# A change to a kernel

A Trainium2 kernel in raw Bass. Each change is traced through the code before it is run; then its result is given, and at the end why.

## The kernel

This version passes the check below. Parts that the changes do not touch are left out, as marked.

~~~python
from contextlib import ExitStack
import numpy as np
import concourse.bass as bass
from concourse import mybir
F32 = mybir.dt.float32
BF16 = mybir.dt.bfloat16
F16 = mybir.dt.float16
I32 = mybir.dt.int32
ALU = mybir.AluOpType
ACT = mybir.ActivationFunctionType
AX = mybir.AxisListType.X
ENG = mybir.EngineType
P = 128
D = 64
HEADS = 4
HD = D // HEADS
K = 5
SLOTS = 5
SPLIT = 3
ROW = SPLIT * D
PAIRS = -(-K // 2)
CH = 7
SUBS = 5
# ... lines 24 to 30 stand in the diff
EPS = 1e-5
def program(nc, x, edges, dst, W1l, b1, W1r, W2l, b2, W2r, Wq, bq, Wk, bk, We, be, Wv, bv, edge_attr, out):
    N = x.shape[0]
    E = dst.shape[0]
    NB = -(-N // P)
    FULL = N // P
    REST = N - FULL * P
    GE = P * K
    G = E // GE
    TURNS = G // SLOTS
    BIG = TURNS // SUBS
    RING = SUBS * SLOTS
# ... lines 43 to 45 left out
    GC = TURNS
    GS = G - GC
    SUM_RING = SUBS * SUM_SLOTS
    ROWS = SUBS * W
    HALF = NB // 2
# ... lines 51 to 54 left out
    h_rows = nc.dram_tensor("h_rows", (NB * P, D), F32, kind="Internal").ap()
# ... lines 56 to 59 left out
    with ExitStack() as ctx:
# ... lines 61 to 64 left out
        def sem(name):
            return ctx.enter_context(nc.semaphore(name))
# ... lines 67 to 69 left out
        node_q = sb("node_q", [P, NB, ROW], BF16)
        degree = sb("degree", [P, NB], F32)
        src_ids = sb("src_ids", [P, RING, K], I32)
# ... lines 73 to 78 stand in the diff
        attr = sums_space[:, 0:at].rearrange("p (i f) -> p i f", i=EE_A)
        edge_space = sb("edge_space", [P, max(tiles_b, SLOTS) * K * D], F32)
        ee_out = (sums_space[:, at:at + tiles_a * K * D].rearrange("p (i f) -> p i f", i=tiles_a),
                  edge_space[:, 0:tiles_b * K * D].rearrange("p (i f) -> p i f", i=tiles_b))
        at += tiles_a * K * D
        counts = sums_space[:, at:at + NB * ROWS].rearrange("p (b r) -> p b r", b=NB)
        many = sums_space[:, at:at + NB * W]
        many16 = sums_space[:, at + NB * W:at + 3 * NB * W // 2].bitcast(F16)
        assert at + NB * ROWS <= NB * ROW // 2
        ee_in = edge_space[:, 0:SLOTS * K * D].rearrange("p (u k f) -> p u k f", u=SLOTS, k=K)
        hot = sb("hot", [P, SLOTS, K, P], BF16)
# ... lines 90 to 95 left out
        clipped = sb("clipped", [P, K * HEADS], F32)
        message = sb("message", [P, SLOTS, K, D], F32)
# ... lines 98 to 109 stand in the diff
            assert spare_at[0] <= SLOTS * K * D
            part = late[:, spare_at[0] - count:spare_at[0]]
            return part if dt == F32 else part.bitcast(dt)
        place, pair, offset, beyond = (spare(SUBS * K) for _ in range(4))
        place_i, block_i, ring_src = (spare(SUBS * K, I32) for _ in range(3))
# ... lines 115 to 117 left out
        rows = spare(D + 1)
        at = EE_A * 2 * PAIRS * D + tiles_a * K * D + NB * ROWS
# ... lines 120 to 123 left out
        at = SLOTS * K * P
# ... lines 125 to 165 left out
        at = 3 * (G + 1)
        irow = later[:, at:at + 4 * G].bitcast(I32).rearrange("p (m g) -> p m g", m=4)
        at += 4 * G
        before = later[:, at:at + G + 1].bitcast(I32)
# ... lines 170 to 172 left out
        before_s = later[:, at:at + GS + 1].bitcast(I32)
# ... lines 174 to 179 left out
        assert at + 2 * GC <= NB * 2 * D
        table = sb("table", [1, G + 8], I32)
        tables = attention_space[0:1].bitcast(I32)
        sum_table, counted_table = tables[:, 0:GS + 8], tables[:, GS + 8:GS + 8 + GC]
        assert GS + 8 + GC <= K * P // 2 + K * D
        ps_sum = psum("ps_sum", [P, 512])
        ps_t = psum("ps_t", [P, 1024])
        ps_e = psum("ps_e", [P, 512])
        ps_hot32 = psum("ps_hot32", [P, 512])
        ps_hot = ps_hot32[:].bitcast(BF16)
# ... lines 190 to 196 stand in the diff
        ps_counts = (ps_kv[:, 0:HALF * W], ps_kv[:, 512:512 + HALF * W])
        ps_windows = (ps_kv[:, 0:SUBS * (D + 1)].rearrange("p (s f) -> p s f", s=SUBS),
# ... lines 199 to 201 left out
        assert W * NB >= P
# ... lines 203 to 205 left out
        assert CH * P <= 896
        HALVES = ((0, 4), (4, CH))
        kvq_parts = [(0, 2, ps_kv[:, 0:512]), (2, 2, ps_kv[:, 512:1024]), (4, 2, ps_e[:]), (6, 1, ps_hot32[:])]
        assert sum(count for _, count, _ in kvq_parts) == CH
# ... lines 210 to 219 left out
        def two_use(kind, c, half):
            at = two_order.index((kind, c, half))
            first, end = HALVES[half]
# ... lines 223 to 242 left out
        def hold(engine):
            engine.nop(nofuse=True)
        class Pass:
            def __init__(self, name):
                self.got = [sem(f"{name}_got{u}") for u in range(SLOTS)]
# ... lines 248 to 253 stand in the diff
                    self.rows, self.row_hot, self.row_summed = (sem(f"{name}_{n}") for n in ("rows", "row_hot", "row_summed"))
                    self.o_got, self.o_hot, self.o_summed, self.o_added, self.o_step = (
# ... lines 256 to 262 stand in the diff
                    self.query = sem("att_query")
                    self.scored = sem("att_scored")
# ... lines 265 to 267 left out
        class Stage:
            def __init__(self, name, layer=False, table=False, norm=False):
# ... lines 270 to 274 left out
                if norm:
                    self.totalled, self.spread = sem(f"{name}_totalled"), sem(f"{name}_spread")
# ... lines 277 to 280 left out
        class Extra:
            def __init__(self):
                self.hot, self.hot_t, self.hot_c = sem("x_hot"), sem("x_hot_t"), sem("x_hot_c")
                self.query = sem("x_query")
                self.hot32, self.summed, self.added = sem("x_hot32"), sem("x_summed"), sem("x_added")
        sum_x, sum_h, att, extra = Pass("sx"), Pass("sh"), Pass("att"), Extra()
# ... lines 287 to 292 left out
        h_rows_v = h_rows.rearrange("(b p) f -> p b f", p=P)
# ... lines 294 to 297 left out
        def counted_words(engine, turn, n):
            _, words = nc.values_load_multi_w_load_instructions(
                counted_table[0:1, bass.ds(turn, n)],
# ... lines 301 to 320 stand in the diff
                b, 0, NB - 1, skip_runtime_bounds_check_because="blocks come from destinations below N, by the table")
        def over_features(a):
            return a.rearrange("p (i o) -> p i o", o=1).to_broadcast([P, CH, D])
        @block.sync
        def _(sp):
            first_sources = PARTS[0][1] * SUM_SLOTS
            sp.dma_start(src_ids[:, 0:first_sources, :], edges_v[:, GC:GC + first_sources, 0:K]).then_inc(ids_in, 16)
            dst_v = dst.rearrange("(q r e) -> q r e", q=TURNS, r=SLOTS)
            for first, end in ((0, WIDE), (WIDE, TURNS)):
                sp.dma_start(dst_all[first:end], dst_v[first:end]).then_inc(dst_landed, 16)
            for i, w in enumerate((W1l, W1r, W2l, W2r, Wk, Wv, Wq, We, We)):
                sp.dma_start(w_in[:, i, :], w).then_inc(w_landed, 16)
            for i, b in enumerate((bk, bv, bq)):
                sp.dma_start(wkvq[D:D + 1, i * D:(i + 1) * D], b.rearrange("(o d) -> o d", o=1)).then_inc(w_landed, 16)
            sp.dma_start(be_row[:, 0, :], be.rearrange("(o d) -> o d", o=1)).then_inc(w_landed, 16)
            for i, b in enumerate((b1, b2)):
                sp.dma_start(bias[:, i, :], b.rearrange("(o d) -> o d", o=1).to_broadcast([P, D])).then_inc(w_landed, 16)
            sp.wait_ge(be_ready, 1)
            sp.dma_start(be_dram.rearrange("s d -> (s d)").rearrange("(o f) -> o f", o=1), be_split[:].rearrange("o s d -> o (s d)")).then_inc(be_stored, 16)
            def store_rows(d, view, tile, parts):
                with sp.Fori(0, CHUNKS) as c:
                    sp.wait_ge(d.ready, c * parts + parts)
                    sp.dma_start(view[:, bass.ds(c * CH, CH), :], tile[:, bass.ds(c * CH, CH), :]).then_inc(d.stored, 16)
            def load_sources(part, ring, landed, slots, first_group):
                sp.wait_ge(ids_in, 16 * landed)
                first, end = PARTS[part]
                sp.dma_start(src_ids[:, first * slots:end * slots, :],
                             edges_v[:, bass.ds(ring * (SUBS * slots) + (first_group + first * slots), (end - first) * slots), 0:K]).then_inc(ids_in, 16)
            def load_destinations(first, count):
                sp.dma_start(dst_ids[:, bass.ds(first * K, count * K)].rearrange("p (g k) -> p g k", g=count),
                             edges_v[:, bass.ds(first, count), K:2 * K]).then_inc(dst_in, 16)
            def load_edges(ring, rings):
                load_destinations(ring * SUM_RING + GC, rings * SUM_RING)
                load_destinations(ring * SUBS, rings * SUBS)
                sp.dma_start(counted_src[:, bass.ds(ring * (SUBS * K), rings * SUBS * K)].rearrange("p (g k) -> p g k", g=rings * SUBS),
                             edges_v[:, bass.ds(ring * SUBS, rings * SUBS), 0:K]).then_inc(dst_in, 16)
            def load_attr(e, per):
                sp.dma_start(attr[:, 0:per, 0:K * D], attr_v[:, bass.ds(e, per), :]).then_inc(attr_in, 16)
            def feed_sums(p, phase, first_e, per):
                def refill(j, T, ring, rings, following, sources):
                    if following:
                        e = first_e + (T * SUBS + j + 1) * per
                        sp.wait_ge(ee_turned, e)
# ... lines 364 to 370 stand in the diff
                    sp.wait_ge(ee_turned, first_e)
                load_attr(first_e, per)
                with sp.Fori(0, BIG - 2) as T:
                    if not phase:
                        sp.wait_ge(dst_in, T * (16 * 3) + 16 * 3)
# ... lines 376 to 378 left out
                if not phase:
                    sp.wait_ge(dst_in, 16 * 3 * (BIG - 1))
                    sp.dma_start(dst_ids[:, G * K:].rearrange("p (g k) -> p g k", g=AHEAD), edges_v[:, 0:AHEAD, K:2 * K]).then_inc(dst_in, 16)
# ... lines 382 to 387 left out
            def feed_attention(p):
                sp.wait_ge(ee_stored, 16 * 2 * BIG * len(PARTS))
                def products(t):
                    for part, (first, end) in enumerate(PARTS):
                        sp.wait_ge(p.message, t * SLOTS + end)
                        sp.dma_start(ee_in[:, first:end].rearrange("p u k f -> p u (k f)"),
                                     ee_v[:, bass.ds(t * SLOTS + first, end - first), :]).then_inc(p.ee[part], 16)
# ... lines 395 to 403 left out
            sp.wait_ge(be_stored, 16)
            for i in range(2 * PAIRS):
                sp.dma_start(be_parts[0:SPLIT, i, :], be_dram).then_inc(be_landed, 16)
# ... lines 407 to 413 left out
            with sp.Fori(0, CHUNKS - 1) as c:
                sp.wait_ge(d_end.normed, c + 1)
                sp.dma_start(out_full[:, bass.ds(c * CH, CH), :], node_x[:, bass.ds(c * CH, CH), D:2 * D]).then_inc(d_end.stored, 16)
            sp.wait_ge(d_end.normed, CHUNKS)
            sp.dma_start(out_full[:, (CHUNKS - 1) * CH:FULL, :], node_x[:, (CHUNKS - 1) * CH:FULL, D:2 * D]).then_inc(d_end.stored, 16)
            sp.dma_start(out[FULL * P:N, :], node_x[0:REST, FULL, D:2 * D]).then_inc(d_end.stored, 16)
            sp.wait_ge(d_end.stored, 16 * (CHUNKS + 1))
        @block.gpsimd
        def _(pool):
# ... lines 423 to 434 left out
            def gather(p, through, phase, table_rows, into, width):
                def row_gather(into_slot, ids, got):
                    nc.gpsimd.indirect_dma_start(
                        out=into_slot, out_offset=None, in_=table_rows, in_offset=bass.IndirectOffsetOnAxis(ap=ids, axis=0),
                    ).then_inc(got, 16)
                def beyond_windows(T, j):
                    skipped, _, _, some = counted_words(ENG.Pool, T * SUBS + j, 1)[0]
                    with pool.If(some):
                        pool.wait_ge(p.number, T * NUMBERS + NUMBERS)
# ... lines 444 to 450 stand in the diff
                            if j == first:
# ... lines 452 to 458 stand in the diff
                                if first_slots_free and at == min(beyond_at):
# ... lines 460 to 466 stand in the diff
                elif phase:
                    with pool.Fori(0, BIG) as T:
                        ring(T, False, SUM_SLOTS)
                else:
                    ring(0, True, SUM_SLOTS)
                    with pool.Fori(1, BIG) as T:
                        ring(T, False, SUM_SLOTS)
# ... lines 474 to 477 left out
            def split_queries(c):
                raw, rest = raw_queries[:, c % 2], raw_queries[:, 2]
                into = node_q[:, c * CH:(c + 1) * CH, :]
                pool.wait_ge(d_kvq.read, c + 1)
                nc.gpsimd.tensor_copy(into[:, :, 0:D], raw).then_inc(split_step, 1)
                pool.wait_ge(split_step, 3 * c + 1)
                nc.gpsimd.tensor_tensor(rest, raw, into[:, :, 0:D], ALU.subtract).then_inc(split_step, 1)
                pool.wait_ge(split_step, 3 * c + 2)
                nc.gpsimd.tensor_copy(into[:, :, D:2 * D], rest).then_inc(split_step, 1)
# ... lines 487 to 495 stand in the diff
                    split_queries(c - 1)
            split_queries(CHUNKS - 1)
            pool.wait_ge(d_kvq.stored, 16 * CHUNKS)
            gather(att, att.message, 2, kv_rows, kv, 2 * D)
# ... lines 500 to 502 left out
        def _(pe):
# ... lines 504 to 510 left out
            last.then_inc(wT, 1)
            pe.wait_ge(w_ready, 1)
            pe.wait_ge(windows_ready, 1)
# ... lines 514 to 520 stand in the diff
                pe.wait_ge(attr_in, landed)
                pe.wait_ge(ee_copied, e + 1)
                for pair in range(PAIRS):
                    tp = nc.tensor.transpose(ps_t[:, pair * P:(pair + 1) * P], attr[:, i, pair * P:(pair + 1) * P], ident[:])
                tp.then_inc(ee_turned, 1)
            def edge_products(e):
                pe.wait_ge(ee_copied, e + 2)
                nc.tensor.matmul(ps_e[:, 0:PAIRS * P], ones16[:], be_parts[:].rearrange("p i d -> p (i d)"), start=True, stop=False)
                for pair in range(PAIRS):
                    mm = nc.tensor.matmul(ps_e[:, pair * P:(pair + 1) * P], attrT[:, pair, :], we2[:],
                                          start=False, stop=(pair == PAIRS - 1))
                mm.then_inc(ee_made, 1)
            def sum_pairs(p, phase, first_e, per, nodes, width, rows_there, there):
                assert per < SUM_SLOTS
                def count_tile(T, s, k):
                    i = T * (SUBS * K) + (s * K + k)
                    if k == 0:
                        pe.wait_ge(p.copied, T * SUBS + s + 1)
                    pe.wait_ge(p.pair_hot, i + 1)
                    for half, bank in enumerate(ps_counts):
                        mm = nc.tensor.matmul(bank, place_hot[:, k, :], pair_hot[:, k, half * HALF * W:(half + 1) * HALF * W],
                                              start=(k == 0), stop=(k == K - 1))
                    mm.then_inc(p.counted, 1)
                def count_rows(T, first, end):
                    if first == 0:
                        pe.wait_ge(p.copied, T * SUBS + SUBS + 1)
                        pe.wait_ge(rows_there, there)
                    for b in range(first, end):
                        mm = nc.tensor.matmul(ps_rows[:, 0:width], counts[:, b, :], nodes[:, b, D:D + width],
# ... lines 550 to 556 stand in the diff
                            mm = nc.tensor.matmul(to[:, s, 0:width], one_hots[0:ROWS, s, :], rows[0:ROWS, 0:width], start=True, stop=True)
                    mm.then_inc(p.row_summed, 1)
                def sum_beyond(T, s):
                    skipped, _, _, some = counted_words(ENG.PE, T * SUBS + s, 1)[0]
                    with pe.If(some):
                        pe.wait_ge(p.o_got, skipped * (16 * K) + 16 * K)
                        hold(pe)
                        with pe.Fori(0, NB) as b:
                            n = skipped * NB + b
# ... lines 566 to 591 stand in the diff
                                sum_beyond(T, beyond_at[at])
                            if at in blocks_at:
                                count_rows(T, *blocks_at[at])
                            e = first_e + t * per + u
                            if 0 < u <= per:
# ... lines 597 to 603 stand in the diff
                tp.then_inc(done, 1)
            def layer_one(d):
                def turn(c):
                    pe.wait_ge(d.meant, c + 1)
                    for half, (first, end, bank) in enumerate(one_banks[c % 2]):
                        if c >= 2:
                            pe.wait_ge(d.copied, 2 * (c - 2) + half + 1)
                        turn_blocks(node_x, c, first, end, bank, d.turned)
                def multiply(c):
                    to = one_products[c % 2]
# ... lines 614 to 616 left out
                    for i in range(CH):
                        mm = nc.tensor.matmul(to[:, i * D:(i + 1) * D], turned_rows[c % 2][:, i, :], w1[:], start=True, stop=True)
                    mm.then_inc(d.product, 1)
# ... lines 620 to 624 left out
            def layer_two(d, kvq):
                def turn(kind, c):
# ... lines 627 to 630 left out
                    for half, (first, end) in enumerate(HALVES):
                        at, bank = two_use(kind, c, half)
# ... lines 633 to 638 left out
                def multiply(c):
                    pe.wait_ge(d.copied, two_use("rows", c, 1)[0] + 1)
                    if c > 0:
                        pe.wait_ge(d.read, c)
                    for i in range(CH):
                        mm = nc.tensor.matmul(ps_q[:, i * D:(i + 1) * D], stageT[:, i, :], w2[:], start=True, stop=True)
                    mm.then_inc(d.product, 1)
                def keys_values_queries(c):
# ... lines 647 to 651 left out
                    for first, count, to in kvq_parts:
                        for i in range(count):
                            mm = nc.tensor.matmul(to[:, i * 3 * D:(i + 1) * 3 * D], stage[0:D + 1, first + i, :], wkvq[:],
                                                  start=True, stop=True)
                    mm.then_inc(kvq.product, 1)
# ... lines 657 to 673 left out
            def query_rows(to, turned, block_rows):
                for k in range(K):
                    for s in range(SPLIT):
                        mm = nc.tensor.matmul(to[:, k * D:(k + 1) * D], turned[:, k, :], block_rows[:, s * D:(s + 1) * D],
# ... lines 678 to 684 left out
            def sum_messages(to, one_hots, messages, done):
                for k in range(K):
                    mm = nc.tensor.matmul(to, one_hots[:, k, :], messages[:, k, :], start=(k == 0), stop=(k == K - 1))
                mm.then_inc(done, 1)
            def extra_queries(p, x, word, u):
                before, first, more = word
# ... lines 691 to 700 left out
            def extra_sums(x, word, u):
                before, first, more = word
# ... lines 703 to 706 left out
            def attend(p, x):
# ... lines 708 to 710 left out
                with pe.Fori(0, TURNS) as t:
                    words = group_words(ENG.PE, t, 1, SLOTS + 2)
# ... lines 713 to 732 left out
        def _(act):
# ... lines 734 to 754 left out
            def layer_two(d, kvq):
                def copy_part(kind, c):
                    for half, (first, end) in enumerate(HALVES):
                        at, bank = two_use(kind, c, half)
# ... lines 759 to 831 left out
            def extra_copies(word):
                before, first, more = word
# ... lines 834 to 842 left out
            words = group_words(ENG.Activation, 0, 0, 1)
# ... lines 844 to 847 left out
            with act.Fori(0, TURNS) as t:
                words = group_words(ENG.Activation, t, 0, SLOTS + 1)
# ... lines 850 to 864 left out
        def _(dve):
# ... lines 866 to 874 left out
            v.engine_nop().then_inc(att.scored, 1)
            for s in (ee_copied, ee_made, sum_x.x_added, sum_h.x_added):
                v.engine_nop().then_inc(s, 1)
# ... lines 878 to 885 stand in the diff
                    v.engine_nop().then_inc(one, 1)
            for _ in range(SLOTS - 1):
                v.engine_nop().then_inc(att.message, 1)
            v.memset(node_x[:, FULL, :], 0.0).then_inc(consts, 1)
# ... lines 890 to 896 stand in the diff
            v.memset(ones16[:], 1.0)
            v.memset(zeros16[:], 0.0)
            v.memset(be_parts[:], 0.0)
            st.link(v.memset(table[:], 0))
# ... lines 901 to 910 left out
            v.tensor_tensor(span[:, 1, :], span[:, 1, :], span[:, 4, :], ALU.bitwise_or).then_inc(span_ready, 1)
# ... lines 912 to 926 left out
            v.engine_nop().then_inc(w_ready, 1)
# ... lines 928 to 934 left out
            v.memset(sum_table, 0)
# ... lines 936 to 938 left out
            st.link(v.tensor_single_scalar(crow_i[:, 0, :], irow[:, 2, 0:GC], P - 1, ALU.bitwise_and))
            v.tensor_copy(window_row[:, 1, :], crow_i[:, 0, :])
            v.tensor_copy(window_row[:, 0, :], irow[:, 2, 0:GC]).then_inc(windows_ready, 1)
# ... lines 942 to 949 stand in the diff
            v.tensor_scalar(crow[:, 3, 0:GC], crow[:, 2, 0:GC], 1.0, float(NB - 1), ALU.add, ALU.min)
            st.link(v.tensor_tensor_scan(crow[:, 1, 1:GC + 1], srow[:, 0, 0:GC], crow[:, 0, 0:GC], 0.0, ALU.mult, ALU.add))
            st.link(v.scalar_tensor_tensor(crow[:, 4, 0:GC], crow[:, 1, 0:GC], float(1 << 15), crow[:, 0, 0:GC], ALU.mult, ALU.add))
            st.link(v.scalar_tensor_tensor(crow[:, 5, 0:GC], crow[:, 3, 0:GC], float(1 << 8), crow[:, 4, 0:GC], ALU.mult, ALU.add))
            st.link(v.scalar_tensor_tensor(crow[:, 6, 0:GC], crow[:, 2, 0:GC], 2.0, crow[:, 5, 0:GC], ALU.mult, ALU.add))
            v.tensor_copy(counted_table[:, 0:GC], crow[:, 6, 0:GC])
            st.link(v.tensor_copy(srow[:, 1, 0:G], irow[:, 0, :]))
            st.link(v.tensor_tensor_scan(srow[:, 2, 1:G + 1], srow[:, 0, 0:G], srow[:, 1, 0:G], 0.0, ALU.mult, ALU.add))
            st.link(v.tensor_copy(before, srow[:, 2, :]))
            v.tensor_copy(table[:, G + 1:G + 2], before[:, G:G + 1])
            v.tensor_tensor(table[:, 1:G + 1], before[:, 0:G], irow[:, 1, :], ALU.bitwise_or)
            dve.wait_ge(windows_spread, 1)
            v.tensor_copy(window, ps_e[:, 0:2 * GC].rearrange("p (m g) -> p m g", m=2)).then_inc(table_ready, 1)
# ... lines 963 to 967 left out
            def add_rows(b, sums, nodes, count_edges):
                if count_edges:
                    v.tensor_tensor(degree[:, bass.ds(b, 1)], degree[:, bass.ds(b, 1)], sums[:, D:D + 1], ALU.add)
                return v.tensor_tensor(nodes[:, bass.ds(b, 1), 0:D], nodes[:, bass.ds(b, 1), 0:D],
                                       sums[:, 0:D].rearrange("p (o f) -> p o f", o=1), ALU.add)
            def sum_one_hots(g, b, into, ready):
                v.scalar_tensor_tensor(into, dst_ids[:, bass.ds((g + GC) * K, K)].rearrange("p (k o) -> p k o", o=1).to_broadcast([P, K, P]),
                                       base[:, bass.ds(b, 1)], sum_columns.rearrange("p (o n) -> p o n", o=1).to_broadcast([P, K, P]),
                                       ALU.subtract, ALU.is_equal).then_inc(ready, 1)
# ... lines 977 to 997 left out
            def beyond_window(p, T, s, nodes, count_edges):
                skipped, _, _, some = counted_words(ENG.DVE, T * SUBS + s, 1)[0]
                with dve.If(some):
                    v.tensor_scalar(outside[:, 0, :], pair[:, s * K:(s + 1) * K], 4096.0, -1e6, ALU.is_lt, ALU.mult).then_inc(p.o_step, 1)
                    dve.wait_ge(p.o_step, skipped * 2 + 1)
                    v.tensor_tensor(outside[:, 1, :], outside[:, 0, :], dst_ids[:, bass.ds(T * (SUBS * K) + s * K, K)], ALU.add).then_inc(p.o_step, 1)
                    dve.wait_ge(p.o_step, skipped * 2 + 2)
                    hold(dve)
                    with dve.Fori(0, NB) as b:
                        n = skipped * NB + b
                        v.scalar_tensor_tensor(sum_hot_x, outside[:, 1, :].rearrange("p (k o) -> p k o", o=1).to_broadcast([P, K, P]),
                                               base[:, bass.ds(b, 1)], sum_columns.rearrange("p (o n) -> p o n", o=1).to_broadcast([P, K, P]),
                                               ALU.subtract, ALU.is_equal).then_inc(p.o_hot, 1)
                        dve.wait_ge(p.o_summed, n + 1)
                        add_rows(b, ps_further, nodes, count_edges).then_inc(p.o_added, 1)
                        dve.wait_ge(p.o_added, n + 2)
# ... lines 1014 to 1060 stand in the diff
                        hold(dve)
                        v.tensor_copy(node_h[:, bass.ds(T * ZEROED, ZEROED), 0:D], zero[:].rearrange("p (b f) -> p b f", b=1).to_broadcast([P, ZEROED, D]))
                        sum_ring(p, T, nodes, count_edges)
                    v.memset(node_h[:, (BIG - 1) * ZEROED:NB, 0:D], 0.0)
                    dve.wait_ge(dst_in, 16 * 3 * (BIG - 1) + 16)
                    sum_ring(p, BIG - 1, nodes, count_edges)
# ... lines 1067 to 1072 stand in the diff
            def centre(c, d):
                z = node_x[:, c * CH:(c + 1) * CH, D:2 * D]
                v.tensor_reduce(total[:, c % 2], z, AX, ALU.add).then_inc(d.totalled, 1)
                dve.wait_ge(d.totalled, c + 1)
                v.scalar_tensor_tensor(z, over_features(total[:, c % 2]), -1.0 / D, z, ALU.mult, ALU.add).then_inc(d.centred, 1)
            def variance(c, d, squared):
                of = var[:, c * CH:(c + 1) * CH]
                dve.wait_ge(d.squared, c + 1)
                v.tensor_reduce(of, squared, AX, ALU.add).then_inc(d.spread, 1)
                dve.wait_ge(d.spread, c + 1)
                v.tensor_scalar(of, of, 1.0 / D, EPS, ALU.mult, ALU.add).then_inc(d.var, 1)
            def inverse_root(c, d):
                dve.wait_ge(d.std, c + 1)
                of = std[:, c * CH:(c + 1) * CH]
                v.reciprocal(of, of).then_inc(d.rooted, 1)
            def products_in(bank):
# ... lines 1089 to 1096 stand in the diff
            for c in range(CHUNKS):
                mean(c, d_one, node_x)
# ... lines 1099 to 1102 left out
                dve.wait_ge(d_one.read, c + 1)
                v.tensor_scalar_max(h, h, 0.0).then_inc(d_one.ready, 1)
# ... lines 1105 to 1112 stand in the diff
                    dve.wait_ge(split_done, c - 1)
                for i, (first, count, part) in enumerate(kvq_parts):
# ... lines 1115 to 1120 left out
            for c in range(CHUNKS):
                z = node_x[:, c * CH:(c + 1) * CH, D:2 * D]
                dve.wait_ge(d_two.product, c + 1)
                v.tensor_tensor(z, z, products_in(ps_q), ALU.add).then_inc(d_two.read, 1)
# ... lines 1125 to 1152 left out
            def add_sums(b, sums):
                nodes = node_x[:, bass.ds(block_at(b), 1), D:2 * D]
                return v.tensor_tensor(nodes, nodes, sums.rearrange("p (o f) -> p o f", o=1), ALU.add)
            def extra_hots(word, g):
                before, first, more = word
# ... lines 1158 to 1163 left out
            def extra_sums(word, g):
                before, first, more = word
                with dve.If(more):
                    with dve.Fori(0, more) as j:
# ... lines 1168 to 1170 left out
                        dve.wait_ge(x.added, n + 1)
                        dve.wait_ge(x.summed, n + 1)
                        add_sums(b, ps_extra[:, 0:D]).then_inc(x.added, 1)
            words = group_words(ENG.DVE, 0, 0, 2)
# ... lines 1175 to 1177 left out
            with dve.Fori(0, TURNS) as t:
                words = group_words(ENG.DVE, t, 1, SLOTS + 3)
# ... lines 1180 to 1197 left out
            word = group_words(ENG.DVE, TURNS, 1, 1)[0]
# ... lines 1199 to 1204 left out
            word = group_words(ENG.DVE, TURNS, 0, 1)[0]
# ... lines 1206 to 1216 left out
def kernel(**inputs):
    import concourse.bacc as bacc
    from concourse.bass_utils import run_bass_kernel_spmd as run
    E = inputs["src"].shape[0]
# ... lines 1221 to 1228 left out
    for n, a in arrays.items():
        a = np.ascontiguousarray(a)
        feeds[f"in_{n}"] = a
        args.append(nc.dram_tensor(f"in_{n}", a.shape, mybir.dt.from_np(a.dtype), kind="ExternalInput").ap())
    shape = tuple(np.asarray(inputs["x"]).shape)
    args.append(nc.dram_tensor("out_0", shape, F32, kind="ExternalOutput").ap())
# ... lines 1235 to 1237 left out
~~~

## The check

Each version is built for the chip and then run in the instruction-level simulator with its race detector on. The run must end, and the outputs must be finite and agree with the reference within bounds. A version can fail by a data race, a semaphore race, a deadlock, NaN or inf, wrong values, a read of memory that it has not written, or a refusal by the build. The simulator fills memory that was never written with NaN and refuses most reads of bytes that still belong to an earlier tile.

## Change 1, to the kernel above

~~~diff
--- before.py
+++ after.py
@@ -24,7 +24,8 @@
 EE_A, EE_B = 3, 2
 AHEAD = 2
 SUM_SLOTS = SLOTS - 1
-HOTS = SUM_SLOTS - AHEAD
+BEHIND = 2
+FREE = SLOTS - 1
 W = 10
 NUMBERS = 4
 PARTS = ((0, 3), (3, 5))
@@ -73,6 +74,8 @@
         dst_ids = sb("dst_ids", [P, (G + AHEAD) * K], I32)
         counted_src = sb("counted_src", [P, GC * K], I32)
         kv = sb("kv", [P, SLOTS, K, 2 * D], F32)
+        kv_space = kv[:].rearrange("p u k f -> p (u k f)")
+        sum_rows = kv_space[:, 0:(SLOTS + 1) * K * (D + 1)].rearrange("p (u k f) -> p u k f", u=SLOTS + 1, k=K)
         tiles_a, tiles_b = ((end - first) * EE_A for first, end in PARTS)
         sums_space = node_q[:].rearrange("p b f -> p (b f)").bitcast(F32)
         at = EE_A * 2 * PAIRS * D
@@ -98,12 +101,13 @@
         def as_hots(tile, first):
             return tile[:, first:first + K * P].rearrange("p (k n) -> p k n", k=K)
         early, late = hot[:].rearrange("p u k n -> p (u k n)").bitcast(F32), message[:].rearrange("p u k d -> p (u k d)")
-        sum_hot = (as_hots(early, 0), as_hots(early, K * P))
-        sum_hot_x = as_hots(late, K * P)
-        row_hots = (as_hots(late, 0), sum_hot_x)
+        sum_hot = (as_hots(early, 0), as_hots(early, K * P), as_hots(late, 0), as_hots(late, K * P))
+        sum_hot_x = as_hots(kv_space, (SLOTS + 1) * K * (D + 1))
+        assert (SLOTS + 1) * K * (D + 1) + K * P <= SLOTS * K * 2 * D
         place_hot = early[:, 2 * K * P:].bitcast(BF16).rearrange("p (k n) -> p k n", k=K)
         between = sb("between", [P, K * NB * W // 2], F32)
         pair_hot = between[:].bitcast(BF16).rearrange("p (k n) -> p k n", k=K)
+        row_hots = (as_hots(between, 0), as_hots(between, K * P))
         spare_at = [2 * K * P]
         def spare(count, dt=F32):
             spare_at[0] += count
@@ -190,7 +194,7 @@
         ps_q = psum("ps_q", [P, 512])
         ps_kv = psum("ps_kv", [P, 1024])
         ps_query = (ps_q, ps_kv[:, 512:1024], ps_q, ps_kv[:, 512:1024], ps_e)
-        ps_main = (ps_sum, ps_q)
+        ps_main = [bank[:, half * (D + 1):(half + 1) * (D + 1)] for bank in (ps_sum, ps_q) for half in range(2)]
         ps_extra = ps_kv[:, 0:512]
         ps_further = ps_hot32[:, 0:D + 1]
         ps_rows = ps_kv[0:ROWS, 0:D + 1]
@@ -248,6 +252,7 @@
                 self.hot = sem(f"{name}_hot")
                 self.summed = sem(f"{name}_summed")
                 self.step = sem(f"{name}_step")
+                self.added = sem(f"{name}_added")
                 if name != "att":
                     self.x_hot, self.x_summed, self.x_added = (sem(f"{name}_x_{n}") for n in ("hot", "summed", "added"))
                     self.pair_hot, self.counted, self.copied = (sem(f"{name}_{n}") for n in ("pair_hot", "counted", "copied"))
@@ -256,7 +261,6 @@
                         sem(f"{name}_o_{n}") for n in ("got", "hot", "summed", "added", "step"))
                     self.number = sem(f"{name}_number")
                 else:
-                    self.added = sem("att_added")
                     self.ee = [sem(f"att_ee{i}") for i in range(len(PARTS))]
                     self.hot_t = sem("att_hot_t")
                     self.hot_c = sem("att_hot_c")
@@ -301,20 +305,26 @@
                 engines=[engine], min_val=0, max_val=2**31 - 1,
                 skip_runtime_bounds_check_because="any word is one of the table's, which are not negative")
             return [((w >> 15) & 127, (w >> 8) & 127, (w >> 1) & 127, w & 1) for w in words]
-        def group_words(engine, turn, ahead, n, of=table, slots=SLOTS):
+        def sum_words(engine, turn, ahead, n):
             _, words = nc.values_load_multi_w_load_instructions(
-                of[0:1, bass.ds(turn * slots + (1 - ahead), n)],
+                sum_table[0:1, bass.ds(turn * SUM_SLOTS + (BEHIND + 1 - ahead), n)],
+                engines=[engine], min_val=0, max_val=2**31 - 1,
+                skip_runtime_bounds_check_because="any word is one of the table's, which are not negative")
+            return [(w & 65535, (w >> 16) & 127, w >> 23) for w in words]
+        def group_words(engine, turn, ahead, n):
+            _, words = nc.values_load_multi_w_load_instructions(
+                table[0:1, bass.ds(turn * SLOTS + (1 - ahead), n)],
                 engines=[engine], min_val=0, max_val=2**31 - 1,
                 skip_runtime_bounds_check_because="any word is one of the table's, which are not negative")
             return [(w & 65535, (w >> 16) & 127, w >> 23) for w in words]
         tiles_at = {}
         for s in range(SUBS):
             for k in range(K):
-                tiles_at.setdefault(3 * s + k // 2, []).append((s, k))
-        copied_at = {3 * s + 2: s for s in range(SUBS)}
-        beyond_at = {3 * s + SUM_SLOTS: s for s in range(SUBS)}
-        first_rows = 3 * SUBS
-        spread = SUM_RING - first_rows
+                tiles_at.setdefault(3 * s + (1 if k < 2 else 2), []).append((s, k))
+        copied_at = {3 * s + 4: s for s in range(SUBS)}
+        beyond_at = {3 * s + SLOTS: s for s in range(SUBS)}
+        first_rows = 3 * SUBS + 1
+        spread = SUM_RING - 1 - first_rows
         blocks_at = {first_rows + i: (i * NB // spread, (i + 1) * NB // spread) for i in range(spread)}
         def block_at(b):
             return nc.s_assert_within(
@@ -364,7 +374,7 @@
                         load_attr(e, per)
                     for part, (_, end) in enumerate(PARTS):
                         if j + 1 == end:
-                            sp.wait_ge(p.hot, (T * SUBS + end) * SUM_SLOTS + 2 + HOTS)
+                            sp.wait_ge(p.summed, (T * SUBS + end) * SUM_SLOTS + FREE)
                             if sources:
                                 load_sources(part, ring, 2 * (phase * BIG + rings) + part, SUM_SLOTS, GC)
                 if phase:
@@ -444,7 +454,7 @@
                         pool.wait_ge(p.o_added, skipped * NB + 1)
                         hold(pool)
                         for k in range(K):
-                            row_gather(into[:, SUM_SLOTS, k, 0:width], ring_src[:, j * K + k:j * K + k + 1], p.o_got)
+                            row_gather(into[:, SLOTS, k, 0:width], ring_src[:, j * K + k:j * K + k + 1], p.o_got)
                 def ring(T, first_slots_free, slots):
                     for j in range(SUBS):
                         for part, (first, _) in enumerate(PARTS):
@@ -452,7 +462,7 @@
                                 pool.wait_ge(ids_in, T * (16 * len(PARTS)) + 16 * (phase * BIG * len(PARTS) + part + 1))
                         for u in range(slots):
                             at = j * slots + u
-                            if not (first_slots_free and j == 0):
+                            if not (first_slots_free and at < SLOTS):
                                 pool.wait_ge(through, T * (SUBS * slots) + at + 1)
                                 hold(pool)
                             if phase < 2 and at in beyond_at:
@@ -460,7 +470,7 @@
                                     pool.wait_ge(table_ready, 1)
                                 beyond_windows(T, beyond_at[at])
                             for k in range(K):
-                                row_gather(into[:, u, k, 0:width], src_ids[:, at, k:k + 1], p.got[u])
+                                row_gather(into[:, at % SLOTS, k, 0:width], src_ids[:, at, k:k + 1], p.got[at % SLOTS])
                 if phase == 2:
                     with pool.Fori(0, BIG) as T:
                         ring(T, False, SLOTS)
@@ -487,9 +497,9 @@
                 pool.wait_ge(split_step, 3 * c + 3)
                 nc.gpsimd.tensor_tensor(into[:, :, 2 * D:], rest, into[:, :, D:2 * D], ALU.subtract).then_inc(split_done, 1)
                 pool.wait_ge(split_done, c + 1)
-            gather(sum_x, sum_x.hot, 0, x, kv, D)
+            gather(sum_x, sum_x.summed, 0, x, sum_rows, D)
             pool.wait_ge(d_one.stored, 16 * CHUNKS)
-            gather(sum_h, sum_h.hot, 1, h_rows, kv, D)
+            gather(sum_h, sum_h.summed, 1, h_rows, sum_rows, D)
             for c in range(CHUNKS):
                 scale(c, d_two)
                 if c > 0:
@@ -514,7 +524,7 @@
             nc.tensor.matmul(ps_e[:, 0:2 * GC], srow[:, 0, 0:P], window_row.rearrange("p m g -> p (m g)"), start=True, stop=True).then_inc(windows_spread, 1)
             def sum_group(to, one_hots, u, done):
                 for k in range(K):
-                    mm = nc.tensor.matmul(to[:, 0:D + 1], one_hots[:, k, :], kv[:, u, k, 0:D + 1],
+                    mm = nc.tensor.matmul(to[:, 0:D + 1], one_hots[:, k, :], sum_rows[:, u, k, :],
                                           start=(k == 0), stop=(k == K - 1))
                 mm.then_inc(done, 1)
             def turn_attr(i, e, landed):
@@ -550,7 +560,7 @@
                                               start=(b == 0), stop=(b == NB - 1))
                     if end == NB:
                         mm.then_inc(p.rows, 1)
-                def sum_rows(T):
+                def sum_windows(T):
                     pe.wait_ge(p.row_hot, T + 1)
                     for to, one_hots in zip(ps_windows, row_hots):
                         for s in range(SUBS):
@@ -566,26 +576,26 @@
                             pe.wait_ge(p.o_added, n + 1)
                             pe.wait_ge(p.o_hot, n + 1)
                             hold(pe)
-                            sum_group(ps_further, sum_hot_x, SUM_SLOTS, p.o_summed)
+                            sum_group(ps_further, sum_hot_x, SLOTS, p.o_summed)
                 with pe.Fori(0, BIG) as T:
                     for j in range(SUBS):
                         t = T * SUBS + j
-                        words = group_words(ENG.PE, t, 0, SUM_SLOTS, sum_table, SUM_SLOTS)
+                        words = sum_words(ENG.PE, t, 0, SUM_SLOTS)
                         for u in range(SUM_SLOTS):
                             at = j * SUM_SLOTS + u
                             before, first, more = words[u]
                             g = t * SUM_SLOTS + u
-                            pe.wait_ge(p.got[u], t * (16 * K) + 16 * K)
-                            pe.wait_ge(p.hot, g + 1 + HOTS)
+                            pe.wait_ge(p.got[at % SLOTS], (T * (SUM_RING // SLOTS) + at // SLOTS) * (16 * K) + 16 * K)
+                            pe.wait_ge(p.hot, g + (1 if at % 2 else 2))
                             hold(pe)
-                            sum_group(ps_main[u % 2], sum_hot[u % 2], u, p.summed)
+                            sum_group(ps_main[at % 4], sum_hot[at % 4], at % SLOTS, p.summed)
                             with pe.If(more):
                                 with pe.Fori(0, more) as i:
                                     n = before + i
                                     pe.wait_ge(p.x_added, n + 1)
                                     pe.wait_ge(p.x_hot, n + 1)
                                     hold(pe)
-                                    sum_group(ps_further, sum_hot_x, u, p.x_summed)
+                                    sum_group(ps_further, sum_hot_x, at % SLOTS, p.x_summed)
                             for s, k in tiles_at.get(at, []):
                                 count_tile(T, s, k)
                             if at in beyond_at:
@@ -597,7 +607,7 @@
                                 edge_products(e - 1)
                             if u < per:
                                 turn_attr(u, e, t * 16 + 16 * (phase * TURNS + 1))
-                    sum_rows(T)
+                    sum_windows(T)
             def turn_blocks(nodes, c, first, end, bank, done, columns_of=slice(None)):
                 for i in range(first, end):
                     tp = nc.tensor.transpose(bank[:, (i - first) * P:(i - first + 1) * P], nodes[:, c * CH + i, columns_of], ident[:])
@@ -878,8 +888,8 @@
             v.engine_nop().then_inc(extra.added, 1)
             v.engine_nop().then_inc(extra.query, 1)
             for p in (sum_x, sum_h):
-                for _ in range(HOTS):
-                    v.engine_nop().then_inc(p.hot, 1)
+                for _ in range(FREE):
+                    v.engine_nop().then_inc(p.summed, 1)
                 for _ in range(K):
                     v.engine_nop().then_inc(p.counted, 1)
                 for one in (p.copied, p.rows, p.o_added):
@@ -890,7 +900,7 @@
             v.memset(node_x[:, 0:FULL, 0:D], 0.0)
             v.memset(degree[:], 0.0)
             v.memset(node_x1[:, :, 2 * D:], 1.0)
-            v.memset(kv[:, :, :, D:D + 1], 1.0)
+            v.memset(sum_rows[:, :, :, D:D + 1], 1.0)
             v.memset(zero[:], 0.0)
             v.memset(attr[:, :, K * D:], 0.0)
             v.memset(we2[:], 0.0)
@@ -942,8 +952,8 @@
             st.link(v.tensor_copy(srow_s[:, 1, 0:GS], irow[:, 0, GC:G]))
             st.link(v.tensor_tensor_scan(srow_s[:, 2, 1:GS + 1], srow[:, 0, 0:GS], srow_s[:, 1, 0:GS], 0.0, ALU.mult, ALU.add))
             st.link(v.tensor_copy(before_s, srow_s[:, 2, :]))
-            v.tensor_copy(sum_table[:, GS + 1:GS + 2], before_s[:, GS:GS + 1])
-            v.tensor_tensor(sum_table[:, 1:GS + 1], before_s[:, 0:GS], irow[:, 1, GC:G], ALU.bitwise_or)
+            v.tensor_copy(sum_table[:, GS + BEHIND + 1:GS + BEHIND + 2], before_s[:, GS:GS + 1])
+            v.tensor_tensor(sum_table[:, BEHIND + 1:GS + BEHIND + 1], before_s[:, 0:GS], irow[:, 1, GC:G], ALU.bitwise_or)
             st.link(v.tensor_single_scalar(crow_i[:, 1, :], irow[:, 2, 0:GC], 7, ALU.arith_shift_right))
             v.tensor_copy(crow[:, 2, 0:GC], crow_i[:, 1, :])
             st.link(v.tensor_copy(crow[:, 0, 0:GC], irow[:, 3, 0:GC]))
@@ -1014,47 +1024,59 @@
                         hold(dve)
             def add_windows(p, T, words, nodes, count_edges):
                 width = D + 1 if count_edges else D
+                dve.wait_ge(p.rows, T + 2)
+                v.tensor_copy(rows[0:ROWS, 0:width], ps_rows[:, 0:width])
                 for i, one_hots in enumerate(row_hots):
                     made = v.scalar_tensor_tensor(one_hots[0:ROWS], row_node[0:ROWS].rearrange("p (k o) -> p k o", o=1).to_broadcast([ROWS, SUBS, P]),
                                                   base[0:ROWS, i:i + 1], sum_columns[0:ROWS].rearrange("p (o n) -> p o n", o=1).to_broadcast([ROWS, SUBS, P]),
                                                   ALU.subtract, ALU.is_equal)
-                dve.wait_ge(p.rows, T + 2)
-                v.tensor_copy(rows[0:ROWS, 0:width], ps_rows[:, 0:width]).then_inc(p.row_hot, 1)
+                made.then_inc(p.row_hot, 1)
                 dve.wait_ge(p.row_summed, T + 1)
                 s = Steps(p.step, T * (2 * SUBS))
                 for sums, which in zip(ps_windows, (2, 1)):
                     for i in range(SUBS):
                         s.link(add_rows(block_at(words[i][which]), sums[:, i, :], nodes, count_edges))
                 hold(dve)
+            def further(p, word, g, nodes, count_edges):
+                before, first, more = word
+                with dve.If(more):
+                    with dve.Fori(0, more) as j:
+                        n = before + j
+                        b = block_at(first + j + 1)
+                        sum_one_hots(nc.s_assert_within(g, 0, GS - 1, skip_runtime_bounds_check_because="the table's first words are 0"),
+                                     b, sum_hot_x, p.x_hot)
+                        dve.wait_ge(p.x_summed, n + 1)
+                        add_rows(b, ps_further, nodes, count_edges).then_inc(p.x_added, 1)
+                        dve.wait_ge(p.x_added, n + 2)
+                        hold(dve)
+            def add_two(p, words, at, n, nodes, count_edges):
+                add_rows(block_at(words[0][1]), ps_main[at % 4], nodes, count_edges).then_inc(p.added, 1)
+                dve.wait_ge(p.added, n)
+                return add_rows(block_at(words[1][1]), ps_main[at % 4 + 1], nodes, count_edges)
             def sum_ring(p, T, nodes, count_edges):
                 ring_numbers(p, T)
                 for j in range(SUBS):
                     t = T * SUBS + j
-                    words = group_words(ENG.DVE, t, 0, SUM_SLOTS + 1, sum_table, SUM_SLOTS)
+                    words = sum_words(ENG.DVE, t, BEHIND + 1, SUM_SLOTS + 2 * BEHIND + 1)
                     for u in range(SUM_SLOTS):
                         at = j * SUM_SLOTS + u
-                        before, first, more = words[u]
                         g = t * SUM_SLOTS + u
-                        sum_one_hots(g + 1, block_at(words[u + 1][1]), sum_hot[(u + 1) % 2], p.hot)
-                        for s, k in tiles_at.get(at, []):
+                        dve.wait_ge(p.summed, g + (FREE + 1 - BEHIND))
+                        hold(dve)
+                        further(p, words[u + 1], g - BEHIND, nodes, count_edges)
+                        if at % 2:
+                            add_two(p, words[u:u + 2], at - 3, T * (SUM_RING // 2) + at // 2 + 1, nodes, count_edges)
+                        sum_one_hots(g + BEHIND, block_at(words[u + 2 * BEHIND + 1][1]), sum_hot[(at + BEHIND) % 4], p.hot)
+                        for s, k in tiles_at.get(at + 1, []):
                             pair_hots(p, T, s, k)
-                        dve.wait_ge(p.hot, g + 2 + HOTS)
-                        dve.wait_ge(p.summed, g + 1)
-                        add_rows(block_at(first), ps_main[u % 2], nodes, count_edges)
-                        with dve.If(more):
-                            with dve.Fori(0, more) as j_more:
-                                n = before + j_more
-                                b = block_at(first + j_more + 1)
-                                sum_one_hots(g, b, sum_hot_x, p.x_hot)
-                                dve.wait_ge(p.x_summed, n + 1)
-                                add_rows(b, ps_further, nodes, count_edges).then_inc(p.x_added, 1)
-                                dve.wait_ge(p.x_added, n + 2)
-                                hold(dve)
                         if at in beyond_at:
                             beyond_window(p, T, beyond_at[at], nodes, count_edges)
                 add_windows(p, T, counted_words(ENG.DVE, T * SUBS, SUBS), nodes, count_edges)
             def sum_pairs(p, nodes, count_edges, destinations_follow):
-                sum_one_hots(0, block_at(group_words(ENG.DVE, 0, 0, 1, sum_table, SUM_SLOTS)[0][1]), sum_hot[0], p.hot)
+                for sums in ps_main[2:]:
+                    v.memset(sums, 0.0)
+                for g, word in enumerate(sum_words(ENG.DVE, 0, 0, BEHIND)):
+                    sum_one_hots(g, block_at(word[1]), sum_hot[g], p.hot)
                 if destinations_follow:
                     with dve.Fori(0, BIG - 1) as T:
                         dve.wait_ge(dst_in, T * (16 * 3) + 16 * 3)
@@ -1067,6 +1089,12 @@
                 else:
                     with dve.Fori(0, BIG) as T:
                         sum_ring(p, T, nodes, count_edges)
+                words = sum_words(ENG.DVE, TURNS, BEHIND, BEHIND)
+                for g, word in zip((GS - 2, GS - 1), words):
+                    dve.wait_ge(p.summed, g + FREE + 1)
+                    further(p, word, g, nodes, count_edges)
+                add_two(p, words, 2, GS // 2, nodes, count_edges).then_inc(p.added, 1)
+                dve.wait_ge(p.added, GS // 2 + 1)
             def mean(c, d, nodes):
                 sums = nodes[:, c * CH:(c + 1) * CH, 0:D]
                 v.tensor_tensor(sums, sums, over_features(degree[:, c * CH:(c + 1) * CH]), ALU.mult).then_inc(d.meant, 1)
@@ -1089,8 +1117,6 @@
                 return bank[:, 0:CH * D].rearrange("p (i f) -> p i f", i=CH)
             dve.wait_ge(dst_in, 16 * 3)
             sum_pairs(sum_x, node_x, True, True)
-            v.engine_nop().then_inc(sum_x.hot, 1)
-            dve.wait_ge(sum_x.hot, GS + 2 + HOTS)
             st.link(v.tensor_scalar_max(degree[:], degree[:], 1.0))
             st.link(v.reciprocal(degree[:], degree[:]))
             dve.wait_ge(x_in, 32)
@@ -1105,8 +1131,6 @@
             xs = node_x[:, :, D:2 * D]
             st.link(v.tensor_tensor(xs, xs, bias[:, 1:2, :].to_broadcast([P, NB, D]), ALU.add))
             sum_pairs(sum_h, node_h, False, False)
-            v.engine_nop().then_inc(sum_h.hot, 1)
-            dve.wait_ge(sum_h.hot, GS + 2 + HOTS)
             v.memset(stage[D:D + 1, :, :], 1.0).then_inc(d_kvq.meant, 1)
             def queries(c):
                 if c >= 2:
~~~

### Trace

1. The hunks, in order.
   - Constants: `HOTS` goes, `BEHIND = 2` and `FREE = 4` arrive.
   - `kv` gets `kv_space` and `sum_rows` (6 slots of K x 65).
   - `sum_hot` becomes four tiles (two in `early`, two in `late`), `sum_hot_x` moves into `kv_space`, `row_hots` into `between`.
   - `ps_main` becomes four 65-column areas, two in `ps_sum` and two in `ps_q`.
   - `p.added` exists for every pass.
   - `sum_words` replaces the old call, with a table shift. Tile, copy, beyond and row positions shift.
   - `sp` and Pool pace on `p.summed`. Gathers use slot `at % 5`, and beyond gathers use slot 5.
   - PE: new `got`, `hot` and slot indices; `sum_rows` renamed `sum_windows`.
   - DVE: pre-increments on `summed`, ones in `sum_rows`, table columns moved, `add_windows` reordered, `further`/`add_two` added, `sum_ring` rewritten, tail added, old `hot` waits removed.

2. Space. `kv` holds 5*5*128 = 3200 words. `sum_rows` takes 6*5*65 = 1950 and `sum_hot_x` runs 1950 to 2590. `late` has 1600 words: hots take 0 to 1280 and `spare_at = [2 * K * P]` starts at 1280. `early` keeps 1280 to 1600 for `place_hot`. `between` needs 1280 of 5*NB*5 words, so NB of at least 52. NB is not printed, so this stays open.

3. Table indices. Group g sits at word g+3. `sum_words(.., t, 3, 9)` starts at 4t, so `words[i]` is group 4t+i-3. Then `words[u+1]` is g-2, `words[u:u+2]` is g-3 and g-2, and `words[u+5]` is g+2. The last read ends at 4(TURNS-1)+9 = GS+5, inside GS+8. Words 0 to 2 are zero by `v.memset(sum_table, 0)`. The last one-hots are for GS+1, reaching dst group G+1, inside `(G + AHEAD) * K`.

4. Gather slots. `p.summed` starts at 4. Pool at position `at` waits for at+1, so groups through at-4 are summed. Slot `at % 5` last held at-5, and its extra matmuls precede group at-4 on PE, whose matmuls run in program order. The first five need no wait. `got` is (T*4 + at//5)*80+80: at=0 gives 80, at=5 gives 160, at=19 gives 320, and T=1 at=0 gives 400, matching five increments of 16 per slot use. Closed. The ones column is written by `v.memset(sum_rows[:, :, :, D:D + 1], 1.0)`, and gathers write only 0:64.

5. PSUM. Does PE enter a bank that DVE reads? At at=3 DVE reads areas 0 and 1 (`(3-3)%4`), after `summed >= 6`, i.e. groups 0 and 1 done. PE may run group 2 or 3 in `ps_q`. Group 4 waits `hot >= 6`, and the sixth one-hot follows `add_two` at step 3. At at=1 DVE reads `ps_q`, and group 2 waits `hot >= 4`, made after that add. Banks stay apart. A second `start=True` in one bank clears bits, not the finished neighbour's data, per the Trainium skill's PSUM page. Groups -2 and -1 are the zeroed `ps_main[2:]`. The memset precedes `ring_numbers`, whose waits are not printed. Closed for PE against DVE.

6. One-hot reuse. Step g writes `sum_hot[(at+2)%4]`, last read by group g-2, and `summed >= g+3` means g-2 is done. Closed. `row_hots` in `between` are written only after `dve.wait_ge(p.rows, T + 2)`. PE issues the rows at 16 to 18, after the last tile at 14, and the next pair hots follow `row_summed`. Closed.

7. Extras. Step g serves group g-2 and needs only groups through g-2. PE in group g-2 waits for `x_hot` after its `summed` increment. Pair tiles made at step `at` need PE through about at-2, and `further` ran earlier in that step. Closed.

8. Beyond windows. At at=5 DVE runs `beyond_window` and waits `o_summed`. PE reaches `sum_beyond` at 5 only after the extras of groups 4 and 5, which DVE serves at steps 6 and 7. If `some` is set there and either group has `more`, both stop for ever. Whether the drawn edges do this cannot be read here, because the inputs are not printed. A possible hang, conditional on data.

9. `copied_at` has no printed user. Tile 0 of s+1 is at 3s+4 on PE and waits for the copy at 3s+4. The copying lines are left out, so this stays undecided.

10. DVE read-modify-write of the node rows. The old loop had `dve.wait_ge(p.hot, g + 2 + HOTS)` after the newest one-hot and before each `add_rows`. That forced the previous add, earlier on DVE, to be complete. The wait is removed. The new pair does `.then_inc(p.added, 1)` on its first add and `dve.wait_ge(p.added, n)`, which orders first before second. The counts fit: at=1 gives 1, at=19 gives 10, and T=1 at=1 gives 11. The second add, returned by `add_two`, gets no increment inside the ring.

11. Does anything order the second add of step g before the first add of step g+2? Take step 17 of a ring with at=19 next. Step 17 adds groups 14 and 15; step 19 adds 16 and 17. Step 19 waits `summed >= 19+3 = 22`, so groups through 17 are done. PE's group 17 waited `hot >= 18` and group 16 `hot >= 18`. The 18th one-hot comes from step 15, before step 17's second add. The step-18 wait reaches only group 16. The step-17 `p.added` wait covers the first add only. The `hot` increments of steps 17 and 18 are waited on by nobody on DVE before step 19. No pair hots fall here (`tiles_at` ends at 14). `hold` is only a nop.

12. Do the two adds touch the same bytes? Few extra blocks per group implies neighbouring groups often share a block, so groups 15 and 16 both update `nodes[:, bass.ds(b, 1), 0:D]`, and `degree` in the first pass. The second add writes what the next first add reads. The Trainium skill says DRAIN does not make a same-engine read-after-write safe and that a semaphore is the ordering. It also measures that one intervening DVE op removes the stale read, and two one-hots intervene here. Values may therefore survive, but a detector that asks for a semaphore sees an unordered pair.

13. The end: `add_windows` links its adds, so the tail's first add is ordered. The final `.then_inc(p.added, 1)` with `GS // 2 + 1` counts GS/2 ring pairs, one tail first add and one tail second add, that is GS/2+2 in all. The ring has 10 per T, BIG*10 = GS/2. The tail's inner wait `GS // 2` is then already met before its own first add, and the last wait `GS // 2 + 1` is met by the first add alone.

14. Recheck of step 13: GS = 4*TURNS and BIG = TURNS // 5, so with TURNS = 5*BIG, GS = 20*BIG and the ring gives 10*BIG = GS/2. The tail's first add makes GS/2+1 and the second GS/2+2. Hence `dve.wait_ge(p.added, n)` with n = GS/2 does not order the tail's two adds, and the last wait does not cover the second before `tensor_scalar_max(degree...)` reads it. Groups GS-2 and GS-1 usually share a block. These adds are adjacent, with no intervening op, on every schedule.

15. Weighing: the tail count is off by one, so adjacent DVE adds on the same rows and the read of `degree` are unordered, certain on every schedule. The ring pair in step 11 is the same kind and comes earlier. The hang of step 8 needs particular data. The forecast is a data race on `node_x`/`degree`.

Verdict before the run: it fails with a data race (chance of passing: 12 in 100).

### Result

The version failed with a data race.

~~~text
RaceCondition: Single-core race (core 0)
READ(degree) without proper synchronization with prior op WRITE(degree) which is DVE instruction #156, but this READ is only synchronized with DVE instructions through #155.
Prior Instruction I-9528 : DVE TensorTensor out=[dt.float32@degree_set:R[DVE_tmp_9535][[98, 128], [1, 1]]] in=[dt.float32@degree_set:R[DVE_tmp_9535][[98, 128], [1, 1]], dt.float32@ps_q_set+129:[[512, 128], [1, 1]]] op=AluOpType.add 
Current Instruction I-9768 : DVE TensorTensor out=[dt.float32@degree_set:R[DVE_tmp_9776][[98, 128], [1, 1]]] in=[dt.float32@degree_set:R[DVE_tmp_9776][[98, 128], [1, 1]], dt.float32@ps_sum_set+64:[[512, 128], [1, 1]]] op=AluOpType.add 
~~~

## Trying a fix

Step 11 found it: #156 (I-9528) adds `ps_q` column 129, `add_two`'s uncounted second add; I-9768 is the next pair's first, from `ps_sum` column 64, covered only through #155. Count and await both adds within `add_two`; step 14's tail slip needs pair `GS // 2 + 1`.

~~~diff
--- before.py
+++ after.py
@@ -1052,6 +1052,7 @@
             def add_two(p, words, at, n, nodes, count_edges):
                 add_rows(block_at(words[0][1]), ps_main[at % 4], nodes, count_edges).then_inc(p.added, 1)
-                dve.wait_ge(p.added, n)
-                return add_rows(block_at(words[1][1]), ps_main[at % 4 + 1], nodes, count_edges)
+                dve.wait_ge(p.added, n * 2 - 1)
+                add_rows(block_at(words[1][1]), ps_main[at % 4 + 1], nodes, count_edges).then_inc(p.added, 1)
+                dve.wait_ge(p.added, n * 2)
             def sum_ring(p, T, nodes, count_edges):
                 ring_numbers(p, T)
@@ -1094,6 +1095,5 @@
                     dve.wait_ge(p.summed, g + FREE + 1)
                     further(p, word, g, nodes, count_edges)
-                add_two(p, words, 2, GS // 2, nodes, count_edges).then_inc(p.added, 1)
-                dve.wait_ge(p.added, GS // 2 + 1)
+                add_two(p, words, 2, GS // 2 + 1, nodes, count_edges)
             def mean(c, d, nodes):
                 sums = nodes[:, c * CH:(c + 1) * CH, 0:D]
~~~

Pair n now raises `p.added` from 2n-2 to 2n, and DVE waits for both values, so no add or later read of `degree` can pass an unfinished one. The ring ends at GS and the tail at GS + 2. No other engine has to move for these waits. Remaining risks are step 8's hang, where `some` and `more` meet in the drawn edges, and a second race behind this one. A pass is more likely than not. Chance of passing: 68 in 100.

The patched version deadlocked.

~~~text
DeadlockException: Deadlock detected!
simulate(): machine quiescent with 8 timeline(s) still parked — deadlock:
  Core 0: DVE waits for PE, PE waits for DVE.
  The program has branches, so an instruction said to be still to come may never run.
  Core 0: DVE is stuck at I-11421 (TensorCopy, kernel.py:1028): sx_rows (Sem140) is 6 and must be >= 7. PE I-4582 (Matmult, kernel.py:559) adds 1 on each pass of its loop, and PE is stuck in that loop at I-4540.
  Core 0: PE is stuck at I-4540 (EventSemaphore, just before kernel.py:527): sx_x_hot (Sem134) is 11 and must be >= 12. DVE I-8934 (TensorScalarPtr, kernel.py:984) adds 1 on each pass of its loop, and DVE is stuck in that loop at I-11421; 41 more instructions would add to it.
[cut]
~~~

### A second try, on top of the first

The run no longer reports the race on `degree`; a deadlock that it hid now shows. The message, cut at its end, has DVE in `add_windows`, with `sx_rows` 6 where T + 2 = 7 is needed, so T is 5. `blocks_at` ends at position 18, and PE runs group 18's extras before those rows. Step 19 serves only group 17; groups 18 and 19 wait for the next ring's steps 0 and 1, behind `add_windows`. PE therefore stops at `sx_x_hot` 11, needing 12. The lag of `further` set this off. The extras of 18 and 19 have to be served before `add_windows`, and once only, so steps 0 and 1 and the tail drop theirs. `beyond_window` has the same slip, step 8's, and moves back by `BEHIND`.

~~~diff
--- before.py
+++ after.py
@@ -1065,5 +1065,6 @@
                         dve.wait_ge(p.summed, g + (FREE + 1 - BEHIND))
                         hold(dve)
-                        further(p, words[u + 1], g - BEHIND, nodes, count_edges)
+                        if at >= BEHIND:
+                            further(p, words[u + 1], g - BEHIND, nodes, count_edges)
                         if at % 2:
                             add_two(p, words[u:u + 2], at - 3, T * (SUM_RING // 2) + at // 2 + 1, nodes, count_edges)
@@ -1071,6 +1072,11 @@
                         for s, k in tiles_at.get(at + 1, []):
                             pair_hots(p, T, s, k)
-                        if at in beyond_at:
-                            beyond_window(p, T, beyond_at[at], nodes, count_edges)
+                        if at - BEHIND in beyond_at:
+                            beyond_window(p, T, beyond_at[at - BEHIND], nodes, count_edges)
+                for u in range(SUM_SLOTS - BEHIND, SUM_SLOTS):
+                    g = t * SUM_SLOTS + u
+                    dve.wait_ge(p.summed, g + FREE + 1)
+                    hold(dve)
+                    further(p, words[u + BEHIND + 1], g, nodes, count_edges)
                 add_windows(p, T, counted_words(ENG.DVE, T * SUBS, SUBS), nodes, count_edges)
             def sum_pairs(p, nodes, count_edges, destinations_follow):
@@ -1092,7 +1098,4 @@
                         sum_ring(p, T, nodes, count_edges)
                 words = sum_words(ENG.DVE, TURNS, BEHIND, BEHIND)
-                for g, word in zip((GS - 2, GS - 1), words):
-                    dve.wait_ge(p.summed, g + FREE + 1)
-                    further(p, word, g, nodes, count_edges)
                 add_two(p, words, 2, GS // 2 + 1, nodes, count_edges)
             def mean(c, d, nodes):
~~~

After step 19 DVE serves groups 18 and 19, so PE can finish the rows and reach `sum_windows`. Word `u + 3` of the last nine is the right group, and no extra block is added twice. A beyond window at position 17 is now met at step 19, after group 17's extras. The last `summed` wait also covers the tail's PSUM reads. Left-out loops on other engines, register lifetimes and a fault in the second pass remain as risks; a pass is likely. Chance of passing: 76 in 100.

The patched version passed the check.

The run confirms that `degree` and the ring-end deadlock are both mended; the patched version was not run on a chip. This cures both: waits order each add, and extras 18 and 19 are served before `add_windows`. The first try's "both values" are 2n-1 and 2n, one for each add of pair n. DVE now waits for the second add before it makes the next one-hots, and `further` no longer lags over the ring's end. No run tested the `beyond_window` move alone, so it is not proven.

## Why change 1 failed

For the check, a same-engine read on DVE needs an explicit drain or a wait that covers the write, by the write's own increment or by that of a later compute instruction of the engine, directly or through another engine that waited for it. That rule comes from the first message; the Trainium skill's Vector page measures stale reads between two consecutive DVE ops without a semaphore, and says that one intervening op removes them. With the one-hots between, the reported pair likely troubles only the checker (not run on a chip). In the pass without `degree`, the tail's adds were adjacent and could read stale rows where the two groups share a block.

The second rule: an engine must not wait for work that stands, in the other engine's order, behind something it serves only later. Before the change each step served its own group's extras, so none were owed when `add_windows` waited.

The trace in hindsight. The forecast of a data race was right. Step 11 decided it, and not the tail that step 15 put first.

Step 7, "Closed": false at the ring's end, though a step without `beyond_window` needs only groups through g-2. `add_windows` waits for `p.rows`, which PE raises only after group 18's extras, and for `row_summed`, which it raises only after group 19's too. The first try's run deadlocked there on the drawn edges.

Step 14, "with no intervening op": false with `count_edges`, where one add stands between two on the same tensor.

The message's row stride 98 gives NB = 98, closing step 2. Step 8's hang appeared in no run; the patched version moves `beyond_window` behind the extras that it named. Steps 5 and 9 rested partly on left-out lines; step 12's "often share a block" and step 14's "usually share a block" were guesses.

To carry over. When a wait is removed or moved in a loop of read-modify-writes on one engine, check that every add, the last of each batch included, is covered by a later wait before the next read of those rows, and count the tail's thresholds too. When a service is made to lag, check that the serving engine nowhere, inside the loop or at its end, waits for work behind what it still owes.
